# A change to a kernel

A Trainium2 kernel in raw Bass. Each change is traced through the code before it is run; then its result is given, and at the end why.

## The inputs

The reference program's inputs, by name, type and shape:

~~~text
x: float32 [4, 256, 128]
ctx_1024: float32 [4, 512, 128]
mask_1xSxS2_bk1: bool [1, 256, 512]
L0_xattn_Wq: float32 [128, 1024]
L0_xattn_bq: float32 [1024]
L0_xattn_Wk: float32 [128, 1024]
L0_xattn_bk: float32 [1024]
L0_xattn_Wv: float32 [128, 1024]
L0_xattn_bv: float32 [1024]
L0_xattn_Wo: float32 [1024, 128]
L0_xattn_bo: float32 [128]
L0_ffn_w_gate: float32 [128, 8]
L0_ffn_b_gate: float32 [8]
L0_ffn_W1: float32 [8, 128, 512]
L0_ffn_b1: float32 [8, 512]
L0_ffn_W2: float32 [8, 512, 128]
L0_ffn_b2: float32 [8, 128]
~~~

## The kernel

This version passes the check below. Parts that the changes do not touch are left out, as marked.

~~~python
from contextlib import ExitStack
import concourse.bass as bass
from concourse import mybir
from concourse.alu_op_type import AluOpType as ALU
ACT = mybir.ActivationFunctionType
AX = mybir.AxisListType
F32 = mybir.dt.float32
BF16 = mybir.dt.bfloat16
I32 = mybir.dt.int32
U8 = mybir.dt.uint8
P = 128
BANK = 512
TAIL = 64
MASKED = -1e30
HUGE = 3e38
EPS = 1e-5
def xattn_moe(nc, x, ctx_in, mask, Wq, bq, Wk, bk, Wv, bv, Wo, bo,
              w_gate, b_gate, W1, b1, W2, b2, out):
    B, S, D = x.shape
    SK = ctx_in.shape[1]
    HD = Wq.shape[1]
    DH = 64
    H = HD // DH
    E = w_gate.shape[1]
    F = W1.shape[2]
    QT = S // P
    NT = B * QT
    N = NT * P
    FT = HD // P
    HC = F // P
    SCALE = DH ** -0.5
# ... lines 32 to 37 stand in the diff
    with ExitStack() as stack:
        def sb(name, shape, dt=F32):
            return stack.enter_context(nc.sbuf_tensor(name, shape, dt))
        def sem(name):
            return stack.enter_context(nc.semaphore(name))
        banks = [stack.enter_context(nc.psum_tensor(f"bank{i}", [P, BANK], F32)) for i in range(8)]
        score_bank = [[banks[0], banks[1]], [banks[2], banks[3]]]
        turn_bank = [banks[4], banks[5]]
# ... lines 46 to 52 stand in the diff
        ctx_all = sb("ctx_all", [P, SK // P, D])
        wq_sb = sb("wq_sb", [P, HD])
        wk_sb = sb("wk_sb", [P, HD])
# ... lines 56 to 61 left out
        bg_wide = sb("bg_wide", [P, 1, E])
# ... lines 63 to 65 left out
        ident = sb("ident", [P, P])
        ident_bf = sb("ident_bf", [P, P], BF16)
        ones = sb("ones", [P, P])
        ones_bf = sb("ones_bf", [P, P], BF16)
        before = sb("before", [P, P], BF16)
        minus_half = sb("minus_half", [P, NT])
        falling = sb("falling", [P, QT, E])
# ... lines 73 to 77 left out
        stats = sb("stats", [P, NT, nc.vector.BN_STATS_DIM])
        mean_var = sb("mean_var", [P, NT, nc.vector.BN_AGGR_DIM])
        var_eps = sb("var_eps", [P, NT])
        rstd = sb("rstd", [P, NT])
        normed = sb("normed", [P, NT, D])
# ... lines 83 to 92 left out
        ctx_T = sb("ctx_T", [P, BANK])
# ... lines 94 to 98 left out
        VO_BLOCKS = H * SK // P
        vo = sb("vo", [P, VO_BLOCKS, D])
# ... lines 101 to 105 left out
        stats2 = sb("stats2", [P, QT, nc.vector.BN_STATS_DIM])
        mean_var2 = sb("mean_var2", [P, QT, nc.vector.BN_AGGR_DIM])
        var_eps2 = sb("var_eps2", [P, QT])
        rstd2 = sb("rstd2", [P, QT])
        token_rows = sb("token_rows", [P, NT, ROW])
        normed2 = sb("normed2", [P, QT, D])
        normed2_T = sb("normed2_T", [P, S])
        logits = sb("logits", [P, QT, E])
        below_max = sb("below_max", [P, QT, E])
        exps = sb("exps", [P, QT, E])
        gate_neg_max = sb("gate_neg_max", [P, QT])
        gate_sum = sb("gate_sum", [P, QT])
        candidates = sb("candidates", [P, QT, E])
        chosen = sb("chosen", [P, QT])
        onehot = sb("onehot", [P, QT, E], BF16)
        seen = sb("seen", [P, E], BF16)
        ranks = sb("ranks", [P, QT, E])
        rank = sb("rank", [P, QT])
        row_of = sb("row_of", [P, NT], I32)
# ... lines 125 to 142 left out
        results = flat[:, TILES * (ROW + P + D):TILES * (ROW + P + 2 * D)].rearrange("p (t d) -> p t d", d=D)
        w1_stage = zero_padded[:, 0:3 * F].rearrange("p (i f) -> p i f", i=3)
        hidden = zero_padded[:, 3 * F:5 * F].rearrange("p (i f) -> p i f", i=2)
        b1_stage = sb("b1_stage", [P, 3, HC])
# ... lines 147 to 157 stand in the diff
        dve_done = sem("dve_done")
        x1_ready = sem("x1_ready")
        var2_ready, rstd2_ready, h_ready = sem("var2_ready"), sem("rstd2_ready"), sem("h_ready")
        router_filled, router_drained = sem("router_filled"), sem("router_drained")
        gate_max_ready, gate_sum_ready = sem("gate_max_ready"), sem("gate_sum_ready")
        onehot_ready, seen_ready, rows_ready, table_ready = map(sem, ("onehot_ready", "seen_ready", "rows_ready", "table_ready"))
        regions_cleared, scattered = sem("regions_cleared"), sem("scattered")
        tile_loaded = [sem(f"tile_loaded{i}") for i in range(TILES)]
        slot_ready, turned, turn_drained = sem("slot_ready"), sem("turned"), sem("turn_drained")
        staged, hid_filled, relu_done = sem("staged"), sem("hid_filled"), sem("relu_done")
        y_filled, plus_ready, result_ready, result_scattered = map(sem, ("y_filled", "plus_ready", "result_ready", "result_scattered"))
        tokens_ready = sem("tokens_ready")
        def semaphores(name):
            return {signal: sem(f"{name}_{signal}") for signal in (
                "ctx_loaded", "mask_ready", "filled", "drained", "odd_drained", "scored", "max_ready",
# ... lines 173 to 180 left out
        def steps(W):
            rotation = [work_bank, turn_bank[0], turn_bank[1]]
            turn = 0
            def rotating(stages):
                nonlocal turn
                for stage in stages:
                    yield "work", stage, rotation[turn % 3]
                    turn += 1
            keys = [("k", m) for m in range(0, FT, 1 if W == SK else 2)]
# ... lines 190 to 215 stand in the diff
                        if g == 0 and j == 1 and b >= 1:
                            yield "normalise", b - 1
                        if room:
                            yield "work", room.pop(0), work_bank
# ... lines 220 to 224 left out
                        if g == 0 and j == 0 and b >= 2:
                            yield "rank", b - 2
                        if room:
# ... lines 228 to 237 stand in the diff
                    yield "turn", held, 0
# ... lines 239 to 248 stand in the diff
                count += kind == "work"
                if kind == "work" and at == stage:
                    return count
# ... lines 252 to 258 stand in the diff
                             ctx_in.rearrange("(c r) k d -> r k c d", r=2)[r, SK - TAIL:SK, :, :]).then_inc(tail_loaded, 16)
            sp.dma_start(wk_sb[:], Wk).then_inc(wk_loaded, 16)
            sp.dma_start(wv_sb[:], Wv).then_inc(wv_loaded, 16)
            sp.dma_start(wo_sb[:], Wo.rearrange("(m p) d -> p m d", p=P)).then_inc(wo_loaded, 16)
            sp.dma_start(wg_sb[:], w_gate).then_inc(router_loaded, 16)
            sp.dma_start(bg_wide[:], b_gate.partition_broadcast(P).unsqueeze(1)).then_inc(router_loaded, 16)
            sp.wait_ge(more_consts, 2)
            sp.dma_start(regions[0:SPARE * P, :].rearrange("(t p) d -> p t d", p=P),
                         empty_row[:].to_broadcast([P, SPARE, ROW])).then_inc(regions_cleared, 16)
            sp.dma_start(regions[N:(E + 1) * N, :].rearrange("(t p) d -> p t d", p=P),
                         empty_row[:].to_broadcast([P, E * NT, ROW])).then_inc(regions_cleared, 16)
            sp.dma_start(w1_sb[:], W1.rearrange("e d f -> d e f")).then_inc(experts_loaded, 16)
# ... lines 271 to 275 left out
            with sp.If(flag == 0):
                for b in range(B):
                    if b:
                        sp.wait_ge(full["drained"], work_until(SK, ("ctx", b - 1)))
                    sp.dma_start(ctx_all[:], ctx_in[b].rearrange("(t p) d -> p t d", p=P)).then_inc(full["ctx_loaded"], 16)
            sp.wait_ge(table_ready, 1)
            sp.wait_ge(scattered, 16 * NT)
            for i in range(TILES):
                row = sp.value_load(first_row[0:1, i:i + 1], min_val=0, max_val=(E + 1) * N - P)
                sp.dma_start(tile_rows[:, i, :], regions[bass.ds(row, P), :]).then_inc(tile_loaded[i], 16)
        @block.gpsimd
        def _(pool):
            pool.memset(ident[:], 0.0).then_inc(cleared, 1)
            pool.memset(ones[:], 1.0).then_inc(consts_made, 1)
            pool.memset(minus_half[:], -0.5).then_inc(consts_made, 1)
            pool.wait_ge(cleared, 1)
# ... lines 292 to 302 stand in the diff
            pool.memset(empty_row[:, :, INDEX], float(N)).then_inc(more_consts, 1)
            pool.iota(falling[:], [[0, QT], [-1, E]], base=E, channel_multiplier=0,
                      allow_small_or_imprecise_dtypes=True).then_inc(more_consts, 1)
# ... lines 306 to 313 left out
            pool.memset(seen[:], 0.0).then_inc(more_consts, 1)
            pool.wait_ge(more_consts, 1)
            pool.affine_select(out=before[:], in_=ones_bf[:], compare_op=ALU.is_gt, fill=0.0, base=0,
# ... lines 317 to 334 stand in the diff
                HB = heads_a_bank(W)
                for j in range(QT):
                    hidden_keys = mask_u8[:, j, SK - W:SK].unsqueeze(1).to_broadcast([P, HB, W])
                    last = pool.tensor_scalar(mask_bias[:, j, :].rearrange("p (h w) -> p h w", w=W),
                                              hidden_keys, MASKED, None, ALU.mult)
                last.then_inc(signals["mask_ready"], 1)
                for kind, at, *rest in steps(W):
                    if kind == "inverse":
                        n, r = number(W, *at), rest[0]
                        pool.wait_ge(signals["inv_ready"], 2 * n + r + 1)
                        p = probs[:, n % 2, r, :].rearrange("p (h w) -> p h w", w=W)
                        inv = inv_sum[:, n % 2, r, 0:HB].unsqueeze(2).to_broadcast([P, HB, W])
                        pool.tensor_tensor(p, p, inv, ALU.mult).then_inc(signals["normalised"], 1)
# ... lines 348 to 351 left out
            pool.wait_ge(flag_ready, 1)
            flag = pool.value_load(short_flag[0:1, 0:1], min_val=0, max_val=1)
            with pool.If(flag == 1):
# ... lines 355 to 362 stand in the diff
                pool.wait_ge(tokens_ready, i + 1)
                pool.wait_ge(result_ready, i + 1)
                pool.indirect_dma_start(out=out_rows, out_offset=bass.IndirectOffsetOnAxis(ap=token_of[:, i:i + 1], axis=0),
# ... lines 366 to 382 left out
        def _(act):
            act.dma_start(bias_rows[0:FT, :], bq.rearrange("(m p) -> m p", p=P)).then_inc(biases_loaded, 16)
            act.dma_start(bias_rows[FT:2 * FT, :], bk.rearrange("(m p) -> m p", p=P)).then_inc(biases_loaded, 16)
            act.dma_start(bias_rows[2 * FT:3 * FT, :], bv.rearrange("(m p) -> m p", p=P)).then_inc(biases_loaded, 16)
            act.dma_start(bias_rows[3 * FT:NB, :], b1.rearrange("e (c p) -> (e c) p", p=P)).then_inc(biases_loaded, 16)
            act.dma_start(wq_sb[:], Wq).then_inc(wq_loaded, 16)
            act.dma_start(bo_wide[:], bo.partition_broadcast(P).unsqueeze(1)).then_inc(bo_loaded, 16)
# ... lines 390 to 398 stand in the diff
            def attention(W, signals):
                HB = heads_a_bank(W)
                width = SK if W == SK else B * W
                def exponentials(n, r):
                    act.wait_ge(signals["max_ready"], 2 * n + r + 1)
                    if n >= 2:
                        act.wait_ge(signals["turn_filled"], 2 * (n - 2) + r + 1)
# ... lines 406 to 423 left out
                count = 0
# ... lines 425 to 433 left out
            act.wait_ge(flag_ready, 1)
            flag = act.value_load(short_flag[0:1, 0:1], min_val=0, max_val=1)
            with act.If(flag == 1):
# ... lines 437 to 443 stand in the diff
            def relu(i):
                act.wait_ge(hid_filled, i + 1)
                if i >= 2:
# ... lines 447 to 463 left out
        def _(pe):
            def queries(bank, b, m0):
                for m in range(m0, m0 + 2):
# ... lines 467 to 473 stand in the diff
                pe.wait_ge(normed_ready, i + 1)
# ... lines 475 to 508 stand in the diff
                        pe.matmul(ranked, ones_bf[:], onehot[:, i, :], start=False, stop=False)
                    last = pe.matmul(ranked, ones_bf[:], seen[:], start=False, stop=True)
                last.then_inc(router_filled, 1)
            def attention(W, signals):
                HB = heads_a_bank(W)
                width = SK if W == SK else B * W
                count = turns = odd = 0
                free_when = {}
                count_at = {}
                def claim(bank, *reads):
                    for signal, value in free_when.get(id(bank), ()):
                        pe.wait_ge(signal, value)
                    free_when[id(bank)] = reads
                def work(stage, bank):
                    nonlocal count, odd
                    count += 1
                    count_at[stage] = count
                    kv = stage[0] in ("k", "v")
# ... lines 527 to 545 stand in the diff
                                             ctx_T[:, 0:width], start=True, stop=True)
                    elif stage[0] == "q":
                        last = queries(bank, *stage[1:])
                    else:
                        _, b, c = stage
                        if c == 0:
                            pe.wait_ge(signals["drained"], max(n for s, n in count_at.items() if s[0] == "v"))
                            pe.wait_ge(signals["odd_drained"], odd)
                            if b == 0:
                                pe.wait_ge(wo_loaded, 16)
                        for k in range(4):
                            blk = c * 4 + k
                            if W == SK:
                                h, t = blk // (SK // P), blk % (SK // P)
                                m, values = h // 2, kv_full[:, h // 2, h % 2, t * P:(t + 1) * P]
                            else:
                                m, values = blk, v_short[:, blk, b, :, :].rearrange("p r k -> p (r k)")
                            last = pe.matmul(bank[:, k * D:(k + 1) * D], values, wo_sb[:, m, :], start=True, stop=True)
                    last.then_inc(signals["filled"], 1)
                def score(b, j, g):
                    n = number(W, b, j, g)
                    if n == 0:
                        pe.wait_ge(consts_made, 4)
# ... lines 569 to 575 stand in the diff
                        bank = score_bank[n % 2][r]
                        if n >= 2:
                            pe.wait_ge(signals["exp_done"], 2 * (n - 2) + r + 1)
# ... lines 579 to 599 left out
                def output(b, j, g):
# ... lines 601 to 604 left out
                            pe.wait_ge(signals["drained"], count_at["vo", b, 2 * groups(W) - 1])
# ... lines 606 to 613 left out
                    last.then_inc(signals["out_filled"], 1)
                for kind, at, *rest in steps(W):
                    if kind == "work":
                        work(at, rest[0])
                    elif kind == "score":
                        score(*at)
                    elif kind == "turn":
                        turn(*at, rest[0])
                    elif kind == "out":
                        output(*at)
                    elif kind == "h_T":
                        claim(work_bank, (router_drained, 3 * at + 1))
                        transpose_rows(at)
                    elif kind == "logits":
                        claim(work_bank, (router_drained, 3 * at + 2))
                        gate_logits(at)
                    elif kind == "rank":
                        claim(work_bank, (router_drained, 3 * at + 3))
                        expert_ranks(at)
            pe.wait_ge(flag_ready, 1)
            flag = pe.value_load(short_flag[0:1, 0:1], min_val=0, max_val=1)
            with pe.If(flag == 1):
# ... lines 636 to 648 stand in the diff
                    pe.wait_ge(turn_drained, i - 1)
                pe.wait_ge(slot_ready, i + 1)
                pe.transpose(banks[4 + i % 2][:, 0:P], slot_normed[:, i, :], ident[:]).then_inc(turned, 1)
            def hidden_tile(i):
# ... lines 653 to 691 left out
        def _(dve):
            def chained(signal):
                links = 0
                def after(instruction):
                    nonlocal links
                    links += 1
                    instruction.then_inc(signal, 1)
                    dve.wait_ge(signal, links)
                return after
# ... lines 701 to 726 stand in the diff
                bias = bq_scaled[:, m:m + 2].unsqueeze(2).to_broadcast([P, 2, S])
# ... lines 728 to 789 stand in the diff
                count = 0
                after = chained(signals["dve_done"])
                def work(stage, bank):
                    nonlocal count
                    count += 1
                    dve.wait_ge(signals["filled"], count)
# ... lines 796 to 802 stand in the diff
                        bias = bias_T[0:DH, col:col + many].unsqueeze(2).to_broadcast([DH, many, width])
                        if W == SK:
                            to = kv_full[0:DH, stage[1]:stage[1] + 1, 0, :]
# ... lines 806 to 817 left out
                    else:
                        _, b, c = stage
# ... lines 820 to 823 left out
                for kind, at, *rest in steps(W):
# ... lines 825 to 837 left out
                    elif kind == "turn":
                        turns += 1
                        dve.wait_ge(signals["turn_filled"], turns)
                        dve.tensor_copy(probs_T[:, rest[0], :], turn_bank[rest[0]][:]).then_inc(signals["turn_drained"], 1)
                    elif kind == "inverse":
                        n, r = number(W, *at), rest[0]
                        dve.wait_ge(signals["exp_done"], 2 * n + r + 1)
                        dve.reciprocal(inv_sum[:, n % 2, r, 0:HB], row_sum[:, n % 2, r, 0:HB]).then_inc(signals["inv_ready"], 1)
                    elif kind == "out":
                        b, j, g = at
                        if g == groups(W) - 1:
                            if b == 0 and j == 0:
                                dve.wait_ge(x_bo_ready, 1)
                            dve.wait_ge(signals["out_filled"], number(W, *at) + 1)
                            dve.scalar_tensor_tensor(out=token_rows[:, b * QT + j, 0:D], in0=out_bank[:, 0:D],
# ... lines 853 to 861 stand in the diff
                        drain_normed(at)
                    elif kind == "logits":
                        choose(at, after)
# ... lines 865 to 867 left out
            flag = dve.value_load(short_flag[0:1, 0:1], min_val=0, max_val=1)
            with dve.If(flag == 1):
# ... lines 870 to 883 stand in the diff
            after(dve.tensor_tensor(pairs[:], tiles_of[:].unsqueeze(1).to_broadcast([1, E, E]), upto[:], ALU.mult))
            after(dve.tensor_reduce(end_of[:], pairs[:], AX.X, ALU.add))
            after(dve.tensor_tensor(passed[:], tile_index[:], end_of[:].unsqueeze(1).to_broadcast([1, TILES, E]), ALU.is_ge))
# ... lines 887 to 892 left out
            dve.scalar_tensor_tensor(out=first_row[:], in0=first_f[:], scalar=-float(P), in1=row_f[:], op0=ALU.mult,
                                     op1=ALU.add).then_inc(table_ready, 1)
# ... lines 895 to 959 left out
~~~

## The check

Each version is built for the chip and then run in the instruction-level simulator with its race detector on. The run must end, and the outputs must be finite and agree with the reference within bounds. A version can fail by a data race, a semaphore race, a deadlock, NaN or inf, wrong values, a read of memory that it has not written, or a refusal by the build. The simulator fills memory that was never written with NaN and refuses most reads of bytes that still belong to an earlier tile.

## Change 1, to the kernel above

~~~diff
--- before.py
+++ after.py
@@ -32,6 +32,7 @@
     MEAN, RSTD, PROB, INDEX = D, D + 1, D + 2, D + 3
     ROW = D + 4
     TILES = NT + E - 1
+    ROUTED = [[QT * b + j for j in range(QT)] for b in range(B - 1)] + [[QT * (B - 1) + j] for j in range(QT)]
     SPARE = TILES - NT
     DVE_ZEROS = FT * SK * 5 // 8
     assert D == P and FT * 2 == H and QT == 2 and F == BANK and SPARE * P <= N
@@ -46,7 +47,8 @@
         work_bank = banks[6]
         out_bank = banks[7]
         x_bank = turn_bank
-        q0_bank = banks[0:4]
+        q0_bank = banks[0:3]
+        tail_bank = banks[3]
         x_tok = sb("x_tok", [P, B, QT, D])
         mask_u8 = sb("mask_u8", [P, QT, SK], U8)
         ctx_tail = sb("ctx_tail", [P, 2, D])
@@ -147,11 +149,13 @@
         token_of = sb("token_of", [P, TILES], I32)
         out_rows = out.rearrange("b s d -> (b s) d")
         regions = nc.dram_tensor("regions", [(E + 1) * N, ROW], F32).ap()
-        x_loaded, mask_loaded, tail_loaded, biases_loaded = map(sem, ("x_loaded", "mask_loaded", "tail_loaded", "biases_loaded"))
+        x_loaded = [sem("x_loaded0"), sem("x_loaded1")]
+        mask_loaded, tail_loaded, biases_loaded = map(sem, ("mask_loaded", "tail_loaded", "biases_loaded"))
         wq_loaded, wk_loaded, wv_loaded, wo_loaded, bo_loaded = map(sem, ("wq_loaded", "wk_loaded", "wv_loaded", "wo_loaded", "bo_loaded"))
         router_loaded, experts_loaded = sem("router_loaded"), sem("experts_loaded")
         cleared, consts_made, more_consts = sem("cleared"), sem("consts_made"), sem("more_consts")
         var_ready, rstd_ready, normed_ready, x_bo_ready = map(sem, ("var_ready", "rstd_ready", "normed_ready", "x_bo_ready"))
+        tail_filled, tail_drained = sem("tail_filled"), sem("tail_drained")
         bias_filled, bias_ready, flag_filled = sem("bias_filled"), sem("bias_ready"), sem("flag_filled")
         x_filled, x_drained, q0_filled, q0_drained = map(sem, ("x_filled", "x_drained", "q0_filled", "q0_drained"))
         far_min_ready, flag_ready, zeros_ready = sem("far_min_ready"), sem("flag_ready"), sem("zeros_ready")
@@ -190,26 +194,28 @@
             values = [("v", m) for m in range(0, FT, 1 if W == SK else 2)]
             held = None
             for b in range(B):
+                room = []
                 if W == SK:
-                    room = []
                     yield from rotating([("ctx", b)] + values + [("vo", b, c) for c in range(2 * groups(W))] + keys)
-                    if b:
-                        yield from rotating([("q", b, m) for m in range(0, FT, 2)])
+                    yield from rotating([("q", b, m) for m in range(0, FT, 2)][-1 if b == 0 else 0:])
+                elif b == 0:
+                    yield from rotating(keys + [("q", 0, FT - 2)])
                 else:
                     room = [("vo", b, 0), ("vo", b, 1)] + [("q", b + 1, m) for m in range(0, FT, 2) if b + 1 < B]
-                    if b == 0:
-                        yield from rotating([("ctx", 0)] + keys)
                 for j in range(QT):
                     for g in range(groups(W)):
                         now = (b, j, g)
                         yield "score", now
+                        if W != SK and b == 0 and j == 1:
+                            yield from rotating(values + [("vo", 0, 0), ("vo", 0, 1)])
                         yield "exp", now, 0
+                        yield "exp", now, 1
                         if W != SK and b == 0 and j == 0:
-                            yield from rotating(values[:2])
-                            yield "exp", now, 1
-                            yield from rotating(values[2:])
-                        else:
-                            yield "exp", now, 1
+                            yield from rotating([("q", 1, m) for m in range(0, FT, 2)])
+                            yield "inverse", now, 0
+                            yield "inverse", now, 1
+                            held = now
+                            continue
                         if held:
                             yield "turn", held, 0
                             yield "turn", held, 1
@@ -228,10 +234,15 @@
                             yield "work", room.pop(0), turn_bank[0]
                         if g == 0 and j == 0 and b >= 1 and W != SK:
                             yield "ln2", b - 1
+                        if g == 0 and j == 1 and b == B - 1:
+                            yield "ln2", b
+                            yield "logits", b - 1
+                            yield "normalise", b
+                            yield "h_T", b
                         yield "inverse", now, 1
                         if room:
                             yield "work", room.pop(0), turn_bank[1]
-                        if g == 0 and j == 1 and b >= 1:
+                        if g == 0 and j == 1 and 1 <= b < B - 1:
                             yield "logits", b - 1
                         held = now
                 if W == SK or b == B - 1:
@@ -239,10 +250,13 @@
                     yield "turn", held, 1
                     if b == B - 1:
                         yield "rank", b - 1
+                        yield "logits", b
                     yield "out", held
                     if b < B - 1:
                         yield "ln2", b
                     held = None
+            yield "rank", B - 1
+            yield "ln2", B
         def work_until(W, stage):
             count = 0
             for kind, at, *_ in steps(W):
@@ -252,7 +266,9 @@
         block = stack.enter_context(nc.Block())
         @block.sync
         def _(sp):
-            sp.dma_start(x_tok[:], x.rearrange("b (p j) d -> p b j d", j=QT)).then_inc(x_loaded, 16)
+            for i in range(2):
+                sp.dma_start(x_tok[:, 2 * i:2 * i + 2, :, :],
+                             x.rearrange("b (p j) d -> p b j d", j=QT)[:, 2 * i:2 * i + 2, :, :]).then_inc(x_loaded[i], 16)
             sp.dma_start(mask_u8[:], mask[0].rearrange("(p j) k -> p j k", j=QT)).then_inc(mask_loaded, 16)
             for r in range(2):
                 sp.dma_start(ctx_tail[r * TAIL:(r + 1) * TAIL, :, :],
@@ -292,11 +308,13 @@
             pool.affine_select(out=ident[:], in_=ident[:], compare_op=ALU.not_equal, fill=1.0, base=0,
                                pattern=[[-1, P]], channel_multiplier=1).then_inc(consts_made, 1)
             pool.memset(zero_padded[:, 0:FT * SK], 0.0).then_inc(zeros_ready, 1)
+            pool.wait_ge(consts_made, 3)
+            for i in range(2):
+                c = slice(i * NT // 2, (i + 1) * NT // 2)
+                pool.wait_ge(var_ready, i + 1)
+                pool.tensor_tensor(rstd[:, c], var_eps[:, c], minus_half[:, c], ALU.pow).then_inc(rstd_ready, 1)
+            pool.tensor_copy(ident_bf[:], ident[:]).then_inc(consts_made, 1)
             pool.memset(zero_padded[:, FT * SK + DVE_ZEROS:2 * FT * SK], 0.0).then_inc(zeros_ready, 1)
-            pool.wait_ge(consts_made, 3)
-            pool.wait_ge(var_ready, 1)
-            pool.tensor_tensor(rstd[:], var_eps[:], minus_half[:], ALU.pow).then_inc(rstd_ready, 1)
-            pool.tensor_copy(ident_bf[:], ident[:]).then_inc(consts_made, 1)
             pool.memset(empty_row[:], 0.0).then_inc(cleared, 1)
             pool.memset(ones_bf[:], 1.0).then_inc(more_consts, 1)
             pool.wait_ge(cleared, 2)
@@ -317,18 +335,20 @@
                                pattern=[[1, P]], channel_multiplier=-1).then_inc(more_consts, 1)
             pool.affine_select(out=upto[:], in_=ones[0:1, 0:E * E].rearrange("p (e k) -> p e k", k=E), compare_op=ALU.is_ge,
                                fill=0.0, base=0, pattern=[[1, E], [-1, E]], channel_multiplier=0).then_inc(more_consts, 1)
-            pool.wait_ge(x_loaded, 16)
+            pool.wait_ge(x_loaded[0], 16)
+            pool.wait_ge(x_loaded[1], 16)
             pool.wait_ge(bo_loaded, 16)
             pool.tensor_tensor(x_bo[:], x_tok[:].rearrange("p b j d -> p (b j) d"), bo_wide[:].to_broadcast([P, NT, D]),
                                ALU.add).then_inc(x_bo_ready, 1)
-            def second_deviation(b):
-                pool.wait_ge(var2_ready, b + 1)
-                pool.tensor_tensor(rstd2[:], var_eps2[:], minus_half[:, 0:QT], ALU.pow).then_inc(rstd2_ready, 1)
-            def scatter_rows(b):
-                if b == 0:
+            def second_deviation(k):
+                n = len(ROUTED[k])
+                pool.wait_ge(var2_ready, k + 1)
+                pool.tensor_tensor(rstd2[:, 0:n], var_eps2[:, 0:n], minus_half[:, 0:n], ALU.pow).then_inc(rstd2_ready, 1)
+            def scatter_rows(k):
+                if k == 0:
                     pool.wait_ge(regions_cleared, 32)
-                pool.wait_ge(rows_ready, b + 1)
-                for t in range(QT * b, QT * (b + 1)):
+                pool.wait_ge(rows_ready, k + 1)
+                for t in ROUTED[k]:
                     pool.indirect_dma_start(out=regions, out_offset=bass.IndirectOffsetOnAxis(ap=row_of[:, t:t + 1], axis=0),
                                             in_=token_rows[:, t, :], in_offset=None).then_inc(scattered, 16)
             def attention(W, signals):
@@ -355,8 +375,7 @@
                 attention(TAIL, short)
             with pool.Else():
                 attention(SK, full)
-            second_deviation(B - 1)
-            scatter_rows(B - 1)
+            scatter_rows(B)
             def scatter_result(i):
                 pool.wait_ge(tile_loaded[i], 16)
                 pool.tensor_copy(token_of[:, i:i + 1], tile_rows[:, i, INDEX:INDEX + 1]).then_inc(tokens_ready, 1)
@@ -390,9 +409,9 @@
             for i in range(2):
                 act.wait_ge(x_filled, i + 1)
                 act.activation(normed_T[:, i * BANK:(i + 1) * BANK], x_bank[i][:], ACT.Copy).then_inc(x_drained, 1)
-            def gate_sums(b):
-                act.wait_ge(gate_max_ready, b + 1)
-                for j in range(QT):
+            def gate_sums(k):
+                act.wait_ge(gate_max_ready, k + 1)
+                for j in range(len(ROUTED[k])):
                     last = act.activation(exps[:, j, :], logits[:, j, :], ACT.Exp, bias=gate_neg_max[:, j:j + 1],
                                           accum_out=gate_sum[:, j:j + 1])
                 last.then_inc(gate_sum_ready, 1)
@@ -437,7 +456,7 @@
                 attention(TAIL, short)
             with act.Else():
                 attention(SK, full)
-            gate_sums(B - 1)
+            gate_sums(B)
             def turned_rows(i):
                 act.wait_ge(turned, i + 1)
                 act.activation(rows_T[:, i * P:(i + 1) * P], banks[4 + i % 2][:, 0:P], ACT.Copy).then_inc(turn_drained, 1)
@@ -467,7 +486,12 @@
                     last = pe.matmul(bank[:, (m - m0) * S:(m - m0 + 1) * S], wq_sb[:, m * P:(m + 1) * P],
                                      normed_T[:, b * S:(b + 1) * S], start=True, stop=True)
                 return last
+            def warm_up(products):
+                for _ in range(products):
+                    last = pe.matmul(out_bank[:, 0:P], ones[:], ones[:], start=True, stop=True)
+                return last
             pe.wait_ge(consts_made, 3)
+            warm_up(8)
             pe.wait_ge(biases_loaded, 64)
             pe.transpose(work_bank[:, 0:NB], bias_rows[:], ident[0:NB, 0:NB]).then_inc(bias_filled, 1)
             for i in range(2):
@@ -475,34 +499,40 @@
                 for t in range(4):
                     last = pe.transpose(x_bank[i][:, t * P:(t + 1) * P], normed[:, i * 4 + t, :], ident[:])
                 last.then_inc(x_filled, 1)
+                if i == 0:
+                    pe.wait_ge(tail_loaded, 32)
+                    for t in range(2):
+                        last = pe.transpose(tail_bank[:, t * P:(t + 1) * P], ctx_tail[:, t, :], ident[:])
+                    last.then_inc(tail_filled, 1)
             pe.wait_ge(far_min_ready, 1)
             pe.matmul(out_bank[0:1, 0:1], far_min[:], ones[:, 0:1], start=True, stop=True).then_inc(flag_filled, 1)
             pe.wait_ge(wq_loaded, 16)
-            for i in range(FT // 2):
+            for i in range(FT // 2 - 1):
                 pe.wait_ge(x_drained, 1)
                 queries(q0_bank[i], 0, 2 * i).then_inc(q0_filled, 1)
             pe.wait_ge(x_drained, 2)
             pe.wait_ge(bias_ready, 1)
-            def transpose_rows(b):
-                pe.wait_ge(h_ready, b + 1)
-                for j in range(QT):
+            pe.wait_ge(tail_drained, 1)
+            def transpose_rows(k):
+                pe.wait_ge(h_ready, k + 1)
+                for j in range(len(ROUTED[k])):
                     last = pe.transpose(work_bank[:, j * P:(j + 1) * P], normed2[:, j, :], ident[:])
                 last.then_inc(router_filled, 1)
-            def gate_logits(b):
-                if b == 0:
+            def gate_logits(k):
+                if k == 0:
                     pe.wait_ge(router_loaded, 32)
-                pe.wait_ge(router_drained, 3 * b + 1)
-                for j in range(QT):
+                pe.wait_ge(router_drained, 3 * k + 1)
+                for j in range(len(ROUTED[k])):
                     last = pe.matmul(work_bank[:, j * E:(j + 1) * E], normed2_T[:, j * P:(j + 1) * P], wg_sb[:],
                                      start=True, stop=True)
                 last.then_inc(router_filled, 1)
-            def expert_ranks(b):
-                if b == 0:
+            def expert_ranks(k):
+                if k == 0:
                     pe.wait_ge(more_consts, 10)
-                pe.wait_ge(onehot_ready, b + 1)
-                if b:
-                    pe.wait_ge(seen_ready, b)
-                for j in range(QT):
+                pe.wait_ge(onehot_ready, k + 1)
+                if k:
+                    pe.wait_ge(seen_ready, k)
+                for j in range(len(ROUTED[k])):
                     ranked = work_bank[:, j * E:(j + 1) * E]
                     pe.matmul(ranked, before[:], onehot[:, j, :], start=True, stop=False)
                     for i in range(j):
@@ -527,19 +557,15 @@
                     odd += kv
                     claim(bank, (signals["drained"], count), *([(signals["odd_drained"], odd)] if kv else []))
                     if stage[0] == "ctx":
-                        if W == SK:
-                            pe.wait_ge(signals["ctx_loaded"], 16 * (stage[1] + 1))
-                            for t in range(SK // P):
-                                last = pe.transpose(bank[:, t * P:(t + 1) * P], ctx_all[:, t, :], ident[:])
-                        else:
-                            pe.wait_ge(tail_loaded, 32)
-                            for t in range(2):
-                                last = pe.transpose(bank[:, t * P:(t + 1) * P], ctx_tail[:, t, :], ident[:])
+                        pe.wait_ge(signals["ctx_loaded"], 16 * (stage[1] + 1))
+                        for t in range(SK // P):
+                            last = pe.transpose(bank[:, t * P:(t + 1) * P], ctx_all[:, t, :], ident[:])
                     elif kv:
                         weights = wk_sb if stage[0] == "k" else wv_sb
                         if stage[1] == 0:
                             pe.wait_ge(wk_loaded if stage[0] == "k" else wv_loaded, 16)
-                            pe.wait_ge(signals["drained"], max(n for s, n in count_at.items() if s[0] == "ctx"))
+                            if W == SK:
+                                pe.wait_ge(signals["drained"], max(n for s, n in count_at.items() if s[0] == "ctx"))
                         for i in range(BANK // width):
                             m = stage[1] + i
                             last = pe.matmul(bank[:, i * width:(i + 1) * width], weights[:, m * P:(m + 1) * P],
@@ -569,7 +595,7 @@
                         pe.wait_ge(signals["mask_ready"], 1)
                     if g == 0 and j == 0:
                         if b == 0:
-                            pe.wait_ge(q0_drained, FT // 2)
+                            pe.wait_ge(q0_drained, FT // 2 - 1)
                         pe.wait_ge(signals["drained"], max(n for s, n in count_at.items() if s[0] == "k" or s[:2] == ("q", b)))
                         pe.wait_ge(signals["odd_drained"], odd)
                     for r in range(2):
@@ -636,13 +662,14 @@
                 attention(TAIL, short)
             with pe.Else():
                 attention(SK, full)
-            pe.wait_ge(router_drained, 3 * (B - 1))
-            transpose_rows(B - 1)
-            gate_logits(B - 1)
-            pe.wait_ge(router_drained, 3 * (B - 1) + 2)
-            expert_ranks(B - 1)
+            warm_up(8)
             pe.wait_ge(router_drained, 3 * B)
-            pe.wait_ge(seen_ready, B)
+            transpose_rows(B)
+            gate_logits(B)
+            pe.wait_ge(router_drained, 3 * B + 2)
+            expert_ranks(B)
+            pe.wait_ge(router_drained, 3 * (B + 1))
+            pe.wait_ge(seen_ready, B + 1)
             pe.matmul(work_bank[0:1, 0:E], ones_bf[:, 0:1], seen[:], start=True, stop=True).then_inc(router_filled, 1)
             def turn_rows(i):
                 if i >= 2:
@@ -701,26 +728,33 @@
             after = chained(dve_done)
             dve.memset(zero_padded[:, FT * SK:FT * SK + DVE_ZEROS], 0.0).then_inc(zeros_ready, 1)
             x_flat = x_tok[:].rearrange("p b j d -> p (b j) d")
-            dve.wait_ge(x_loaded, 16)
-            for t in range(NT):
-                last = dve.bn_stats(stats[:, t, :], x_flat[:, t, :])
-            after(last)
-            for t in range(NT):
-                last = dve.bn_aggr(mean_var[:, t, :], stats[:, t, :])
-            after(last)
-            dve.tensor_scalar(var_eps[:], mean_var[:, :, 1], EPS, None, ALU.add).then_inc(var_ready, 1)
+            for i in range(2):
+                tiles = range(i * NT // 2, (i + 1) * NT // 2)
+                dve.wait_ge(x_loaded[i], 16)
+                for t in tiles:
+                    last = dve.bn_stats(stats[:, t, :], x_flat[:, t, :])
+                after(last)
+                for t in tiles:
+                    last = dve.bn_aggr(mean_var[:, t, :], stats[:, t, :])
+                after(last)
+                c = slice(tiles[0], tiles[-1] + 1)
+                dve.tensor_scalar(var_eps[:, c], mean_var[:, c, 1], EPS, None, ALU.add).then_inc(var_ready, 1)
+            def normalise_half(i):
+                dve.wait_ge(rstd_ready, i + 1)
+                for t in range(i * NT // 2, (i + 1) * NT // 2):
+                    last = dve.tensor_scalar(normed[:, t, :], x_flat[:, t, :], mean_var[:, t, 0:1], rstd[:, t:t + 1],
+                                             ALU.subtract, ALU.mult)
+                last.then_inc(normed_ready, 1)
+            normalise_half(0)
             dve.wait_ge(mask_loaded, 16)
             dve.tensor_reduce(far_min[:], mask_u8[:, :, 0:SK - TAIL], AX.XY, ALU.min).then_inc(far_min_ready, 1)
             dve.wait_ge(bias_filled, 1)
             dve.tensor_copy(bias_T[:], work_bank[:, 0:NB]).then_inc(bias_ready, 1)
-            dve.wait_ge(rstd_ready, 1)
-            for t in range(NT):
-                last = dve.tensor_scalar(normed[:, t, :], x_flat[:, t, :], mean_var[:, t, 0:1], rstd[:, t:t + 1],
-                                         ALU.subtract, ALU.mult)
-                if t % 4 == 3:
-                    last.then_inc(normed_ready, 1)
+            normalise_half(1)
             dve.wait_ge(bias_ready, 1)
             dve.tensor_scalar(bq_scaled[:], bias_T[:, 0:FT], SCALE, None, ALU.mult).then_inc(bias_ready, 1)
+            dve.wait_ge(tail_filled, 1)
+            dve.tensor_copy(ctx_T[:, 0:B * TAIL], tail_bank[:, 0:B * TAIL]).then_inc(tail_drained, 1)
             dve.wait_ge(flag_filled, 1)
             dve.tensor_scalar(short_flag[:], out_bank[0:1, 0:1], float(P), None, ALU.is_equal).then_inc(flag_ready, 1)
             def drain_queries(bank, b, m):
@@ -728,62 +762,66 @@
                 return dve.scalar_tensor_tensor(out=q_T[:, b % 2, m:m + 2, :], in0=bank[:].rearrange("p (m s) -> p m s", s=S),
                                                 scalar=SCALE, in1=bias, op0=ALU.mult, op1=ALU.add)
             dve.wait_ge(bias_ready, 2)
-            for i in range(FT // 2):
+            for i in range(FT // 2 - 1):
                 dve.wait_ge(q0_filled, i + 1)
                 drain_queries(q0_bank[i], 0, 2 * i).then_inc(q0_drained, 1)
-            def second_statistics(b):
-                for j in range(QT):
-                    dve.wait_ge(x1_ready, QT * b + j + 1)
-                    last = dve.bn_stats(stats2[:, j, :], token_rows[:, QT * b + j, 0:D])
-                return last
-            def second_aggregate():
-                for j in range(QT):
+            def second_statistics(k, after):
+                for j, t in enumerate(ROUTED[k]):
+                    dve.wait_ge(x1_ready, t + 1)
+                    last = dve.bn_stats(stats2[:, j, :], token_rows[:, t, 0:D])
+                after(last)
+                for j in range(len(ROUTED[k])):
                     last = dve.bn_aggr(mean_var2[:, j, :], stats2[:, j, :])
-                return last
-            def second_variance():
-                dve.tensor_scalar(var_eps2[:], mean_var2[:, :, 1], EPS, None, ALU.add).then_inc(var2_ready, 1)
-            def second_normalise(b):
-                dve.wait_ge(rstd2_ready, b + 1)
-                if b:
-                    dve.wait_ge(router_filled, 3 * (b - 1) + 1)
-                for j in range(QT):
-                    last = dve.tensor_scalar(normed2[:, j, :], token_rows[:, QT * b + j, 0:D], mean_var2[:, j, 0:1],
+                after(last)
+                n = len(ROUTED[k])
+                dve.tensor_scalar(var_eps2[:, 0:n], mean_var2[:, 0:n, 1], EPS, None, ALU.add).then_inc(var2_ready, 1)
+            def second_normalise(k):
+                dve.wait_ge(rstd2_ready, k + 1)
+                if k:
+                    dve.wait_ge(router_filled, 3 * (k - 1) + 1)
+                for j, t in enumerate(ROUTED[k]):
+                    last = dve.tensor_scalar(normed2[:, j, :], token_rows[:, t, 0:D], mean_var2[:, j, 0:1],
                                              rstd2[:, j:j + 1], ALU.subtract, ALU.mult)
                 last.then_inc(h_ready, 1)
-                dve.tensor_copy(token_rows[:, QT * b:QT * (b + 1), MEAN], mean_var2[:, :, 0])
-                dve.tensor_copy(token_rows[:, QT * b:QT * (b + 1), RSTD], rstd2[:])
-            def drain_normed(b):
-                dve.wait_ge(router_filled, 3 * b + 1)
-                dve.tensor_copy(normed2_T[:], work_bank[:, 0:S]).then_inc(router_drained, 1)
-            def wide(column):
-                return column.unsqueeze(2).to_broadcast([P, QT, E])
-            def choose(b, after):
-                if b == 0:
+                t, n = ROUTED[k][0], len(ROUTED[k])
+                dve.tensor_copy(token_rows[:, t:t + n, MEAN], mean_var2[:, 0:n, 0])
+                dve.tensor_copy(token_rows[:, t:t + n, RSTD], rstd2[:, 0:n])
+            def drain_normed(k):
+                n = len(ROUTED[k])
+                dve.wait_ge(router_filled, 3 * k + 1)
+                dve.tensor_copy(normed2_T[:, 0:n * P], work_bank[:, 0:n * P]).then_inc(router_drained, 1)
+            def wide(column, n):
+                return column[:, 0:n].unsqueeze(2).to_broadcast([P, n, E])
+            def choose(k, after):
+                n = len(ROUTED[k])
+                if k == 0:
                     dve.wait_ge(more_consts, 10)
                     dve.wait_ge(router_loaded, 32)
-                dve.wait_ge(router_filled, 3 * b + 2)
-                dve.tensor_tensor(logits[:], work_bank[:, 0:QT * E].rearrange("p (j e) -> p j e", e=E),
-                                  bg_wide[:].to_broadcast([P, QT, E]), ALU.add).then_inc(router_drained, 1)
-                dve.wait_ge(router_drained, 3 * b + 2)
-                dve.tensor_reduce(gate_neg_max[:], logits[:], AX.X, ALU.max, negate=True).then_inc(gate_max_ready, 1)
-                dve.wait_ge(gate_max_ready, b + 1)
-                after(dve.tensor_tensor(below_max[:], logits[:], wide(gate_neg_max[:]), ALU.add))
-                after(dve.scalar_tensor_tensor(out=candidates[:], in0=below_max[:], scalar=0.0, in1=falling[:],
-                                               op0=ALU.is_equal, op1=ALU.mult))
-                after(dve.tensor_reduce(chosen[:], candidates[:], AX.X, ALU.max))
-                dve.tensor_tensor(onehot[:], falling[:], wide(chosen[:]), ALU.is_equal).then_inc(onehot_ready, 1)
-                dve.wait_ge(gate_sum_ready, b + 1)
-                after(dve.reciprocal(token_rows[:, QT * b:QT * (b + 1), PROB], gate_sum[:]))
-            def place(b, after):
-                dve.wait_ge(router_filled, 3 * b + 3)
-                dve.tensor_tensor(ranks[:], work_bank[:, 0:QT * E].rearrange("p (j e) -> p j e", e=E), onehot[:],
-                                  ALU.mult).then_inc(router_drained, 1)
-                dve.wait_ge(router_drained, 3 * b + 3)
-                after(dve.tensor_reduce(rank[:], ranks[:], AX.X, ALU.add))
-                dve.scalar_tensor_tensor(out=row_of[:, QT * b:QT * (b + 1)], in0=chosen[:], scalar=float(N), in1=rank[:],
+                dve.wait_ge(router_filled, 3 * k + 2)
+                dve.tensor_tensor(logits[:, 0:n, :], work_bank[:, 0:n * E].rearrange("p (j e) -> p j e", e=E),
+                                  bg_wide[:].to_broadcast([P, n, E]), ALU.add).then_inc(router_drained, 1)
+                dve.wait_ge(router_drained, 3 * k + 2)
+                dve.tensor_reduce(gate_neg_max[:, 0:n], logits[:, 0:n, :], AX.X, ALU.max, negate=True).then_inc(gate_max_ready, 1)
+                dve.wait_ge(gate_max_ready, k + 1)
+                after(dve.tensor_tensor(below_max[:, 0:n, :], logits[:, 0:n, :], wide(gate_neg_max, n), ALU.add))
+                after(dve.scalar_tensor_tensor(out=candidates[:, 0:n, :], in0=below_max[:, 0:n, :], scalar=0.0,
+                                               in1=falling[:, 0:n, :], op0=ALU.is_equal, op1=ALU.mult))
+                after(dve.tensor_reduce(chosen[:, 0:n], candidates[:, 0:n, :], AX.X, ALU.max))
+                dve.tensor_tensor(onehot[:, 0:n, :], falling[:, 0:n, :], wide(chosen, n), ALU.is_equal).then_inc(onehot_ready, 1)
+            def place(k, after):
+                t, n = ROUTED[k][0], len(ROUTED[k])
+                dve.wait_ge(gate_sum_ready, k + 1)
+                after(dve.reciprocal(token_rows[:, t:t + n, PROB], gate_sum[:, 0:n]))
+                dve.wait_ge(router_filled, 3 * k + 3)
+                dve.tensor_tensor(ranks[:, 0:n, :], work_bank[:, 0:n * E].rearrange("p (j e) -> p j e", e=E),
+                                  onehot[:, 0:n, :], ALU.mult).then_inc(router_drained, 1)
+                dve.wait_ge(router_drained, 3 * k + 3)
+                after(dve.tensor_reduce(rank[:, 0:n], ranks[:, 0:n, :], AX.X, ALU.add))
+                dve.scalar_tensor_tensor(out=row_of[:, t:t + n], in0=chosen[:, 0:n], scalar=float(N), in1=rank[:, 0:n],
                                          op0=ALU.mult, op1=ALU.add).then_inc(rows_ready, 1)
-                after(dve.tensor_tensor(seen[:], seen[:], onehot[:, 0, :], ALU.add))
-                dve.tensor_tensor(seen[:], seen[:], onehot[:, 1, :], ALU.add).then_inc(seen_ready, 1)
+                for j in range(n - 1):
+                    after(dve.tensor_tensor(seen[:], seen[:], onehot[:, j, :], ALU.add))
+                dve.tensor_tensor(seen[:], seen[:], onehot[:, n - 1, :], ALU.add).then_inc(seen_ready, 1)
             def attention(W, signals):
                 HB = heads_a_bank(W)
                 width = SK if W == SK else B * W
@@ -796,7 +834,7 @@
                     if stage[0] == "ctx":
                         last = dve.tensor_copy(ctx_T[:, 0:width], bank[:, 0:width])
                     elif stage[0] in ("k", "v"):
-                        if count == 2:
+                        if stage[1] == 0:
                             dve.wait_ge(zeros_ready, 3)
                         many = BANK // width
                         col = (FT if stage[0] == "k" else 2 * FT) + stage[1]
@@ -853,9 +891,7 @@
                                                      scalar=dead_row[:, j:j + 1], in1=x_bo[:, b * QT + j, :],
                                                      op0=ALU.add, op1=ALU.add).then_inc(x1_ready, 1)
                     elif kind == "ln2":
-                        after(second_statistics(at))
-                        after(second_aggregate())
-                        second_variance()
+                        second_statistics(at, after)
                     elif kind == "normalise":
                         second_normalise(at)
                     elif kind == "h_T":
@@ -870,14 +906,11 @@
                 attention(TAIL, short)
             with dve.Else():
                 attention(SK, full)
-            after(second_statistics(B - 1))
-            after(second_aggregate())
-            second_variance()
-            second_normalise(B - 1)
-            drain_normed(B - 1)
-            choose(B - 1, after)
-            place(B - 1, after)
-            dve.wait_ge(router_filled, 3 * B + 1)
+            second_normalise(B)
+            drain_normed(B)
+            choose(B, after)
+            place(B, after)
+            dve.wait_ge(router_filled, 3 * (B + 1) + 1)
             after(dve.tensor_copy(counts[:], work_bank[0:1, 0:E]))
             after(dve.tensor_tensor(pairs[:], counts[:].unsqueeze(2).to_broadcast([1, E, E]), thresholds[:], ALU.is_gt))
             after(dve.tensor_reduce(tiles_of[:], pairs[:], AX.X, ALU.add))
~~~

### Trace

1. Hunks in order.
 - ROUTED: router groups. `x_tok[:, 2 * i:2 * i + 2]` over two halves implies B=4, NT=8; four old `q0_bank` banks imply FT=8. ROUTED = [0,1], [2,3], [4,5], [6], [7], so k runs 0..4.
 - q0_bank loses banks[3], which becomes tail_bank.
 - x_loaded becomes two semaphores; tail_filled and tail_drained are new.
 - steps: short path reordered; at b=3, j=1 new "ln2" 3, "logits" 2, "normalise" 3, "h_T" 3; later "logits" 3, "rank" 3, "ln2" 4.
 - SP loads x in halves; Pool computes rstd in halves; scatter_rows, gate_sums and second_deviation take k.
 - PE: warm_up on out_bank, tail transposes, three q0 products, router functions by k, end of kernel uses group 4.
 - DVE: halved LayerNorm, tail copy to ctx_T, router functions by k, PROB write moved into place.

2. x halves. SP increments x_loaded[0] and x_loaded[1] by 16 each, separately. DVE half i waits `x_loaded[i]` for its four tiles; Pool's x_bo waits both. var_ready reaches 1 then 2, and Pool waits `var_ready, i + 1`. normalise_half(0) waits rstd_ready 1, half 1 waits 2. DVE aggregates pass through `after(last)`, where the last instruction's semaphore is waited for. `pool.wait_ge(consts_made, 3)` precedes the read of minus_half. Closed.

3. Tail bank. PE waits `tail_loaded` 32 and ident (consts_made 3), then writes columns 0..255 of banks[3]. DVE waits `tail_filled, 1` and copies B*TAIL = 256 columns to ctx_T. PE waits `tail_drained, 1` before attention, so both the score use of banks[3] and the short path's k products are ordered after the copy. q0 now uses banks 0..2 for m=0,2,4; m=6 comes from `("q", 0, FT - 2)`, and in the full path from the slice `[-1:]`. score waits on the ("q", 0) count. Closed by those waits.

4. Opening warm_up. `pe.wait_ge(consts_made, 3)` covers ones, which Pool has filled. The flag matmul into out_bank follows on PE; the Trainium skill (TensorE page) states that matmuls complete in program order. Closed.

5. zeros_ready: `count == 2` becomes `stage[1] == 0`. That test holds at ("k",0) and ("v",0), before the first write of either kind. The semaphore receives three increments, two on Pool and one on DVE, and none of the Pool producers waits on attention. Closed.

6. Short steps at b=0. After score (0,0,0), the exps, q products for b=1, and both inverses run, then `held = now; continue`. At (0,1,0) values and vo run between score and exp. PE's vo stage waits drained for the latest "v", already counted. q for b=1 goes to q_T slot 1, b=0 reads slot 0. No wait here points forward in printed lines.

7. Router order. Does every group still finish its three phases before the next starts? The printed yields give "rank" b-2 at j=0 of b, and "normalise" b-1 at j=1. The yield of "h_T" for 0..2 is in left-out lines. The old logits gate at j=1 places h_T 0, 1, 2 ahead of logits 0, 1, 2, since `pe.wait_ge(router_drained, 3 * k + 1)` stands in gate_logits. For b=3, j=1, g=0 the new yields are "ln2" 3, "logits" 2, "normalise" 3, "h_T" 3. "rank" 2 stands only after the j and g loops, in `if b == B - 1: yield "rank", b - 1`. So the order at the end is h_T 2, logits 2, h_T 3, rank 2, logits 3, rank 3. Group 3 starts before group 2's third phase.

8. Values of router_filled, one increment per phase. Groups 0 and 1 give 6. h_T 2 gives 7, logits 2 gives 8, h_T 3 gives 9, rank 2 would give 10. The final DVE wait `3 * (B + 1) + 1` = 16 equals five groups of three plus the counting matmul, so one increment per phase is the intended total.

9. DVE at h_T 3: `drain_normed(at)` runs `dve.wait_ge(router_filled, 3 * k + 1)` with k=3, so it needs 10. After h_T 3 the value is 9. Could something reach 10 without DVE? The next producer is rank 2 on PE.

10. PE at h_T 3: `claim(work_bank, (router_drained, 3 * at + 1))` first waits for logits 2's entry, 3*2+2 = 8, which choose(2) delivers. It then records (router_drained, 10). transpose_rows(3) waits h_ready 4, given by second_normalise(3), whose own wait is router_filled 3*2+1 = 7. The transpose completes. The next claim of work_bank, rank 2 at the latest, waits router_drained 10. Drains so far: 8, and drain_normed(3) would make only 9.

11. Both sides together: DVE sits at router_filled >= 10 with value 9, and PE reaches the claim at router_drained >= 10 with value 8. The 10th fill is rank 2 behind that claim; the 9th drain is behind DVE's wait. Even with the drain at 9, the claim would lack one more, which is place(2). This holds in either branch, since both generators pass the same b=3, j=1, g=0 yields.

12. Can the semaphore rise elsewhere? PE's trailing group 4 and the counting matmul come after attention, on the blocked engine. Any work stage from room on work_bank would hit the same claim earlier; turn-bank stages increment `filled`, not router_filled. No escape appears.

13. Remaining places. The PROB write in place(2) would precede gate_sums(3), as rank 2 is before logits 3. ln2 3 needs x1_ready 7, tile 6's output; its yield position is in left-out lines.

14. Closing warm_up(8) writes out_bank. The last DVE read of out_bank is the x1_ready add; PE's rank 3 waits only router_drained 11 and onehot_ready 4, both made by choose(3), ahead of that read. Nothing printed orders the read before the warm-up matmul, a possible data race. It lies after the blocked claim on PE, so it is not reached.

15. Weighing: the crossed router counts at h_T 3 are certain on every schedule and come before the out_bank hazard. The forecast is that the run halts with DVE in drain_normed(3) and PE in the next work_bank claim: a deadlock.

Verdict before the run: it deadlocks (chance of passing: 4 in 100).

### Result

The version deadlocked.

~~~text
DeadlockException: Deadlock detected!
simulate(): machine quiescent with 21 timeline(s) still parked — deadlock:
  core 0 I-1090: parked on SemWait { wait: SyncWait { sync_type: semaphore, id: 138, ant_name: Some("gate_max_ready"), wait_mode: sem_ge_imm, wait_value: Some(4), wait_reg: None }, receive_overhead_ns: 8 }
  core 0 I-2324: parked on SemWait { wait: SyncWait { sync_type: semaphore, id: 181, ant_name: Some("short_normalised"), wait_mode: sem_ge_imm, wait_value: Some(16), wait_reg: None }, receive_overhead_ns: 29 }
  core 0 I-403: parked on SemWait { wait: SyncWait { sync_type: semaphore, id: 180, ant_name: Some("short_inv_ready"), wait_mode: sem_ge_imm, wait_value: Some(16), wait_reg: None }, receive_overhead_ns: 35 }
  core 0 I-6313: parked on SemWait { wait: SyncWait { sync_type: semaphore, id: 136, ant_name: Some("router_filled"), wait_mode: sem_ge_imm, wait_value: Some(10), wait_reg: None }, receive_overhead_ns: 7 }
[cut]
~~~

## Trying a fix

Steps 9 to 11: `router_filled` 10 is `drain_normed(3)`; `short_inv_ready` and `short_normalised` 16 await the later `inverse` of n=7, `gate_max_ready` 4 awaits `choose(3)`. The message is cut. Repair: `h_T` 3 after `rank` 2; step 14's `warm_up` must await the last `out_bank` read.

~~~diff
--- before.py
+++ after.py
@@ -239,5 +239,4 @@
                             yield "logits", b - 1
                             yield "normalise", b
-                            yield "h_T", b
                         yield "inverse", now, 1
                         if room:
@@ -251,4 +250,5 @@
                     if b == B - 1:
                         yield "rank", b - 1
+                        yield "h_T", b
                         yield "logits", b
                     yield "out", held
@@ -663,4 +663,5 @@
             with pe.Else():
                 attention(SK, full)
+            pe.wait_ge(x1_ready, NT)
             warm_up(8)
             pe.wait_ge(router_drained, 3 * B)
~~~

`rank` 2 makes fill and drain 9, then `h_T` 3 makes 10 and `logits` 3 makes 11, as the formulas count. `normed2` holds group 3 meanwhile, since its next writer waits for fill 10. `x1_ready` reaches NT, one per tile, without needing anything after the warm-up, so the new wait closes the `out_bank` race. The left-out handlers and phases never reached before are the remaining risk; passing is likely. Chance of passing: 80 in 100.

The patched version passed the check.

The run confirms that with `h_T` 3 after `rank` 2 the router counts match and the check passes; the patched version was not run on a chip. The patch cures the deadlock, and gives up transposing group 3's only tile before `"inverse", now, 1`. The `x1_ready` wait orders the closing `warm_up` after the last `out_bank` read; no run tested that hunk alone. The printed lines show no further place to mend.

## Why change 1 failed

The rule comes from the code: `router_filled` and `router_drained` are single counters, and `3 * k + 1` names group k's transpose only if group k-1 has finished all three phases. Before the change group 3 ran after attention, behind `pe.wait_ge(router_drained, 3 * (B - 1))`, so the phases could not cross. A chip would hang too: the Trainium skill's page on debugging hangs lists an unsatisfiable set of semaphore waits as a cause (not run).

The trace in hindsight. Step 8's count of 9 against the 10 that step 9 reads decided it.

Step 11, "PE reaches the claim at router_drained >= 10", is false: PE likely stops earlier, at the turn of number 7, whose wait stands in left-out lines; the message's wait for `short_normalised` 16 fits it. Step 15's "PE in the next work_bank claim" and step 14's "after the blocked claim" repeat it. The claim's own shortage (8 drains at the stall, 9 even after `drain_normed(3)`, against 10) is real but lies behind that turn.

Step 14, "waits only router_drained 11 and onehot_ready 4", omits `seen_ready` 3. That comes from place(2), before the out_bank read, so the hazard stands. The patched version closes it with the `x1_ready` wait; no run shows that race.

Step 7's placing of h_T 0 to 2 rested on left-out lines; that the wait for 10 is never met fits it.

To carry over. When a schedule change lets a phase of one group run before the last phase of an earlier group, recount every wait whose value is computed from the group's number (here `3 * k + c`) on a counter that the phases share, from the first crossed pair on, and follow what each stalled engine still owes the others.
